# A change to a kernel

A Trainium2 kernel in raw Bass. Each change is traced through the code before it is run; then its result is given, and at the end why.

## The inputs

From the reference program:

~~~python
kernel_name = 'mk_sandwich_d4_jaxref_r4_fef1c5'
~~~

The reference program's inputs, by name, type and shape:

~~~text
L0_attn_x: float32 [8, 512, 256]
L0_attn_norm1_w: float32 [256]
L0_attn_norm2_w: float32 [256]
L0_attn_conv_w: float32 [256, 4]
L0_attn_conv_b: float32 [256]
L0_attn_wq: float32 [256, 256]
L0_attn_wk: float32 [256, 256]
L0_attn_wv: float32 [256, 256]
L0_attn_wb: float32 [256, 16]
L0_attn_wa: float32 [256, 16]
L0_attn_wo: float32 [256, 256]
L0_attn_wg: float32 [256, 691]
L0_attn_wu: float32 [256, 691]
L0_attn_wd: float32 [691, 256]
L0_ffn_router_w: float32 [256, 16]
L0_ffn_wg_r: float32 [16, 256, 64]
L0_ffn_wu_r: float32 [16, 256, 64]
L0_ffn_wd_r: float32 [16, 64, 256]
L0_ffn_wg_s: float32 [2, 256, 128]
L0_ffn_wu_s: float32 [2, 256, 128]
L0_ffn_wd_s: float32 [2, 128, 256]
L1_attn_fw_in_w: float32 [1024, 256]
L1_attn_fw_conv_w: float32 [512, 1, 4]
L1_attn_fw_conv_b: float32 [512]
L1_attn_fw_xproj_w: float32 [48, 512]
L1_attn_fw_dt_w: float32 [512, 16]
L1_attn_fw_dt_b: float32 [512]
L1_attn_fw_Alog: float32 [512, 16]
L1_attn_fw_Dp: float32 [512]
L1_attn_fw_out_w: float32 [256, 512]
L1_attn_bw_in_w: float32 [1024, 256]
L1_attn_bw_conv_w: float32 [512, 1, 4]
L1_attn_bw_conv_b: float32 [512]
L1_attn_bw_xproj_w: float32 [48, 512]
L1_attn_bw_dt_w: float32 [512, 16]
L1_attn_bw_dt_b: float32 [512]
L1_attn_bw_Alog: float32 [512, 16]
L1_attn_bw_Dp: float32 [512]
L1_attn_bw_out_w: float32 [256, 512]
L1_attn_proj_w: float32 [256, 512]
L1_attn_proj_b: float32 [256]
L1_attn_ln_w: float32 [256]
L1_attn_ln_b: float32 [256]
L1_ffn_router_w: float32 [8, 256]
L1_ffn_w1: float32 [8, 512, 256]
L1_ffn_w2: float32 [8, 256, 512]
L2_attn_W_hash: float32 [256, 16]
L2_attn_W_q: float32 [256, 256]
L2_attn_b_q: float32 [256]
L2_attn_W_v: float32 [256, 256]
L2_attn_b_v: float32 [256]
L2_attn_W_o: float32 [256, 256]
L2_attn_b_o: float32 [256]
L2_ffn_CB: float32 [256, 256]
L2_ffn_SCB: float32 [256]
L2_ffn_bias: float32 [256]
L3_attn_w_attn: float32 [256, 768]
L3_attn_w_proj: float32 [256, 256]
L3_attn_decay_raw: float32 [16]
L3_ffn_w_freq_real: float32 [256, 256]
L3_ffn_w_freq_imag: float32 [256, 256]
L3_ffn_bias: float32 [256]
~~~

## The kernel

This version passes the check below. Parts that the changes do not touch are left out, as marked.

~~~python
from contextlib import ExitStack
import numpy as np
import concourse.bass as bass
from concourse import mybir
F32 = mybir.dt.float32
BF16 = mybir.dt.bfloat16
I32 = mybir.dt.int32
U32 = mybir.dt.uint32
ALU = mybir.AluOpType
ACT = mybir.ActivationFunctionType
AX = mybir.AxisListType
P = 128
BATCH, SEQ, DIM = 8, 512, 256
TPB = SEQ // P
NT = BATCH * TPB
KC = DIM // P
# ... lines 17 to 21 left out
    def mark(self, ins):
        self.n += 1
        return ins.then_inc(self.sem, 1)
# ... lines 25 to 27 left out
    def link(self, ins):
        self.mark(ins)
        self.wait()
# ... lines 31 to 52 left out
        sb = lambda name, shape, dt=F32: ctx.enter_context(nc.sbuf_tensor(name, shape, dt))
        self.X = sb("X", [P, NT, DIM])
        self.ident = sb("ident", [P, P])
        self.ident_bf = sb("ident_bf", [P, P], BF16)
# ... lines 57 to 68 left out
    chain.mark(dve.scalar_tensor_tensor(out=y, in0=t, scalar=1.5, in1=y, op0=ALU.subtract, op1=ALU.mult))
# ... lines 70 to 77 left out
def norm_stage(dve, chain, core, tiles, stage, eps=LN_EPS):
# ... lines 79 to 100 left out
        last = dve.tensor_scalar(xn[:, j, :], tiles[j], core.mv[:, j, 0:1], core.rs[:, 0, j:j + 1], ALU.subtract, ALU.mult)
# ... lines 102 to 105 left out
def back_stage(dve, chain, core, b, y, stage, y_read=None):
# ... lines 107 to 111 left out
        last = dve.tensor_scalar(core.tmp[:, j, :], y[:, j, :], core.mv[:, j, 0:1], core.rs[:, 0, j:j + 1],
                                 ALU.subtract, ALU.mult)
# ... lines 114 to 121 left out
def back(dve, chain, core, b, y, y_read=None):
# ... lines 123 to 133 left out
    core.first_loaded, core.x_loaded = (ctx.enter_context(nc.semaphore(n)) for n in ("first_loaded", "x_loaded"))
# ... lines 135 to 151 left out
def epilogue(core, out_dram, rows=range(BATCH)):
# ... lines 153 to 163 left out
    HEADS, HD = 16, 16
    QK = 2 * DIM
    with ExitStack() as ctx:
        sb = lambda n, shape, dt=F32: ctx.enter_context(nc.sbuf_tensor(f"{name}_{n}", shape, dt))
# ... lines 168 to 179 left out
        pt = ps("pt", [P, KC, SEQ])
        pq = ps("pq", [P, 2, 2, SEQ])
        loaded, consts = sem("loaded"), sem("consts")
        xn_ready, turned, xs_ready, conv_ready, xc_ready = (sem(n) for n in ("xn_ready", "turned", "xs_ready", "conv_ready", "xc_ready"))
        tile_ready, tile_read, qk_ready, sq_ready, qk_done = (sem(n) for n in ("tile_ready", "tile_read", "qk_ready", "sq_ready", "qk_done"))
        chain_dve = sem("chain_dve")
        block = sem.block()
# ... lines 187 to 199 left out
            def row(b, last=False, more=True):
                pe.wait_ge(xc_ready, b + 1)
                for j in range(TPB):
                    wait_from(pe, tile_read, 3 * (TPB * b + j - 1))
                    for half, (lo, hi) in enumerate(((0, QK), (QK, 3 * DIM + 2 * HEADS))):
                        for k in range(KC):
                            done = pe.matmul(pq[:, j % 2, half, 0:hi - lo], xc[:, k, j * P:(j + 1) * P], w[:, k, lo:hi],
                                             start=k == 0, stop=k == KC - 1)
                    done.then_inc(tile_ready, 1)
                    if j == 1 and not last:
                        turn_input(b + 1)
# ... lines 211 to 249 left out
            def row(b):
                pool.wait_ge(qk_ready, TPB * (b + 1))
                wait_from(pool, qk_done, b)
                own = qkv[:, :, 0:2 * HD, bass.ds(HEADS * b, HEADS)]
                pool.tensor_tensor(sq[:, :, :, :], own, own, ALU.mult).then_inc(sq_ready, 1)
# ... lines 255 to 300 left out
            def row(b, last=False, more=True):
                if not last:
                    convolve(b + 1)
                lengths(b)
                if more:
                    dve.wait_ge(turned, b + 2)
                    front_rms(b + 2)
                chain.restart()
# ... lines 309 to 326 left out
    HEADS, HD = 16, 16
    SPANS = SEQ // P
    GROUPS = 3 * HD // 4
# ... lines 330 to 333 left out
        sb = lambda n, shape, dt=F32: ctx.enter_context(nc.sbuf_tensor(f"{name}_{n}", shape, dt))
# ... lines 335 to 348 left out
        block = sem.block()
# ... lines 350 to 468 left out
    HEADS, HD = 16, 16
    I = wg_dram.shape[1]
# ... lines 471 to 473 left out
        sb = lambda n, shape, dt=F32: ctx.enter_context(nc.sbuf_tensor(f"{name}_{n}", shape, dt))
# ... lines 475 to 478 left out
        oT = sb("oT", [P, KC, SEQ])
# ... lines 480 to 483 left out
        wo, wg, wu = sb("wo", [P, KC, DIM]), sb("wg", [P, KC, I]), sb("wu", [P, KC, I])
        wd, nw = sb("wd", [P, NB, DIM]), sb("nw", [P, KC])
        sq = sb("sq", [P, TPB])
        pt = ps("pt", [P, KC, SEQ])
        pgu = ps("pgu", [P, 2, 2, SEQ])
        py = ps("py", [P, TPB, DIM])
        loaded = sem("loaded")
        os_ready, o_sent, oT_ready, mix_ready, hn_ready, hn_sent, hnT_ready = (
            sem(n) for n in ("os_ready", "o_sent", "oT_ready", "mix_ready", "hn_ready", "hn_sent", "hnT_ready"))
        gu_ready, silu_ready, mid_ready, y_ready, y_read, chain_dve = (
            sem(n) for n in ("gu_ready", "silu_ready", "mid_ready", "y_ready", "y_read", "chain_dve"))
        block = sem.block()
# ... lines 496 to 504 left out
        LOADS = 16 * (4 + NB)
        @block.gpsimd
        def _(pool):
            def row(b):
                wait_from(pool, o_sent, b)
                pool.tensor_copy(os[:, :, :].rearrange("p j (h e) -> p j h e", e=HD),
                                 o[:, :, :, bass.ds(HEADS * b, HEADS)].rearrange("p j e h -> p j h e")).then_inc(os_ready, 1)
# ... lines 512 to 576 left out
            def row(b, p, first=False, last=False, more=True):
                for m in range(NB):
                    act.wait_ge(gu_ready, NB * b + m + 1)
                    wait_from(act, mid_ready, NB * b + m - 1)
                    act.activation(act_g[0:sizes[m], m % 2, :], pgu[0:sizes[m], m % 2, 0, :], ACT.Silu).then_inc(silu_ready, 1)
                    if m == AT_OUTPUTS and not last:
                        copy_outputs(b + 1)
                    if m == AT_NORMALISED and not last:
                        copy_normalised(b + 1, 1 - p)
# ... lines 586 to 654 left out
def wait_from(eng, sem, value):
    if not isinstance(value, int) or value > 0:
        eng.wait_ge(sem, value)
# ... lines 658 to 662 left out
    AT_TURN, AT_LOGITS, AT_WEIGHTS = 3, 5, 7
    name = "moe0"
    with ExitStack() as ctx:
        sb = lambda n, shape, dt=F32: ctx.enter_context(nc.sbuf_tensor(f"{name}_{n}", shape, dt))
# ... lines 667 to 675 left out
        prob = sb("prob", [P, TPB, E])
        total = sb("total", [P, 4, TPB])
        best = sb("best", [P, TPB, 8])
        at = sb("at", [P, TPB, 8], U32)
# ... lines 680 to 689 left out
        py = ps("py", [P, TPB, DIM])
        router_loaded, loaded, consts = sem("router_loaded"), sem("loaded"), sem("consts")
        xn_ready, turned, xT_ready = sem("xn_ready"), sem("turned"), sem("xT_ready")
# ... lines 693 to 696 left out
        block = sem.block()
# ... lines 698 to 786 left out
            def row(b, p, first=False, last=False, more=True):
                for m in range(NB):
                    act.wait_ge(gu_ready, NB * b + m + 1)
                    wait_from(act, h_ready, NB * b + m - 1)
                    act.activation(act_g[:, m % 2, :], pgu[:, m % 2, 0, :], ACT.Silu).then_inc(silu_ready, 1)
                    if last:
                        continue
                    if 0 <= m - AT_TURN < KC:
                        copy_input(b + 1, 1 - p, m - AT_TURN)
                    if m == AT_LOGITS + 1:
                        exps(b + 1)
                    if m == AT_WEIGHTS:
                        copy_weights(b + 1, 1 - p)
# ... lines 800 to 862 left out
def mamba_direction(core, name, flipped, c_dram, part_dram, w, proj_dram, post=None):
# ... lines 864 to 866 left out
    R = w["dt_w"].shape[0]
# ... lines 868 to 873 left out
    RING = 4
# ... lines 875 to 883 left out
        sb = lambda n, shape, dt=F32: ctx.enter_context(nc.sbuf_tensor(f"{name}_{n}", shape, dt))
# ... lines 885 to 890 left out
        pick = sb("pick", [P, N, P], BF16)
# ... lines 892 to 907 left out
        py = ps("py", [P, 2, SEQ])
        pw = ps("pw", [P, 2, SEQ])
        loaded, late_loaded, consts = sem("loaded"), sem("late_loaded"), sem("consts")
# ... lines 911 to 919 left out
        block = sem.block()
        LOADS, LATE_LOADS = 16 * 6, 16 * (4 + (3 if post else 0))
# ... lines 922 to 943 left out
            def row(b):
                sp.wait_ge(c_stored, 16 * (b + 1))
                for s in range(STEPS):
                    q = s % NQ
                    wait_from(sp, hc_ready, STEPS * b + s - RING + 1)
                    sp.dma_start(Cs[:, s % RING, :, :], c_dram[b % 2, Q * q:Q * q + Q, :].rearrange("(a n) t -> a (n t)", a=1)
                                 .broadcast_to([P, Q * SEQ])).then_inc(c_loaded[s % RING], 16)
                    if s == 18 and b + 1 < BATCH:
                        store_c(b + 1)
                    if s == 6 and post and b > 0:
                        fetch(b - 1)
                    if s == 26 and not post and b > 0:
                        store(b - 1)
# ... lines 957 to 1168 left out
            def row(b, p, first=False, last=False, more=True):
                for s in range(STEPS):
                    if s + AHEAD < STEPS:
                        decay(b, p, s + AHEAD)
                    elif not last:
                        decay(b + 1, 1 - p, s + AHEAD - STEPS)
                    if s == ACT_AT["xT"] and not first:
                        tail(b - 1, 1 - p, last)
                    if not last:
                        head(b + 1, 1 - p, s)
                chain.restart()
# ... lines 1180 to 1270 left out
            def normalise(b, stage):
                if stage == 0:
                    wait_from(dve, turned, b)
                    wait_from(dve, proj_ready, 2 * (b - 2))
                front_stage(dve, chain, core, b, xn, xn_ready, stage)
# ... lines 1276 to 1368 left out
def rows_in_pairs(eng, row):
    row(0, 0, first=True)
    with eng.Fori(0, (BATCH - 4) // 2) as pair:
        row(pair * 2 + 1, 1)
        row(pair * 2 + 2, 0)
    row(BATCH - 3, 1)
    row(BATCH - 2, 0, more=False)
    row(BATCH - 1, 1, last=True, more=False)
# ... lines 1377 to 1380 left out
    part = nc.dram_tensor("part", (P, NT, DIM), F32, kind="Internal").ap()
    mamba_direction(core, "fw", False, c_rows[0], part, fw, proj_w[0:DIM, :])
    mamba_direction(core, "bw", True, c_rows[1], part, bw, proj_w[DIM:2 * DIM, :], (proj_b, ln_w, ln_b))
def expert_mlp_layer(core, router_dram, w1_dram, w2_dram):
    nc = core.nc
    E, _, H = w1_dram.shape
    HC = H // P
    UP = E * HC
    AT_TURN, AT_LOGITS = 3, 4
    name = "moe1"
    with ExitStack() as ctx:
        sb = lambda n, shape, dt=F32: ctx.enter_context(nc.sbuf_tensor(f"{name}_{n}", shape, dt))
        ps = lambda n, shape: ctx.enter_context(nc.psum_tensor(f"{name}_{n}", shape, F32))
# ... lines 1394 to 1401 left out
        at = sb("at", [P, TPB, 8], U32)
# ... lines 1403 to 1410 left out
        pt = ps("pt", [P, KC, SEQ])
        ph = ps("ph", [P, 2, SEQ])
        py = ps("py", [P, 2, TPB, DIM])
        loaded, consts = sem("loaded"), sem("consts")
        w_loaded = [sem(f"w_loaded{e}") for e in range(2)]
        xn_ready, turned, xT_ready = sem("xn_ready"), sem("turned"), sem("xT_ready")
        logits_ready, gap_ready, exps_ready = sem("logits_ready"), sem("gap_ready"), sem("exps_ready")
        up_ready, h_ready, y_ready, y_read, chain_dve = sem("up_ready"), sem("h_ready"), sem("y_ready"), sem("y_read"), sem("chain_dve")
        block = sem.block()
# ... lines 1420 to 1488 left out
            def row(b, p, first=False, last=False, more=True):
                for e in range(E):
                    wait_from(act, y_ready, E * b + e - 1)
                    for c in range(HC):
                        act.wait_ge(up_ready, UP * b + HC * e + c + 1)
                        act.activation(hT[:, e % 2, c, :], ph[:, c % 2, :], ACT.Gelu).then_inc(h_ready, 1)
                    if e == AT_TURN and not last:
                        copy_input(b + 1, 1 - p)
                    if e == AT_LOGITS + 1 and not last:
                        exp_gap(b + 1)
# ... lines 1499 to 1502 left out
        def _(dve):
# ... lines 1504 to 1518 left out
            def weigh(b, p):
                dve.wait_ge(exps_ready, b + 1)
                chain.link(dve.tensor_scalar(gap[:, 2, :], gap[:, 1, :], 1.0, None, ALU.add))
                chain.link(dve.reciprocal(share[:, 0, :], gap[:, 2, :]))
                chain.link(dve.tensor_tensor(share[:, 1, :], gap[:, 1, :], share[:, 0, :], ALU.mult))
                for i, to in enumerate((gate[:, p], second)):
                    for j in range(TPB):
                        chain.mark(dve.tensor_scalar(to[:, j, :], number[:, :], atf[:, j, i:i + 1], share[:, i, j:j + 1],
                                                     ALU.is_equal, ALU.mult))
                chain.wait()
                chain.link(dve.tensor_tensor(gate[:, p, :, :], gate[:, p, :, :], second[:, :, :], ALU.add))
            def row(b, p, first=False, last=False, more=True):
                for e in range(E):
                    dve.wait_ge(y_ready, E * b + e + 1)
                    for j in range(TPB):
# ... lines 1534 to 1536 left out
                        else:
                            ins = dve.scalar_tensor_tensor(out=acc[:, j, :], in0=py[:, e % 2, j, :], scalar=g, in1=acc[:, j, :],
# ... lines 1539 to 1552 left out
def bucket_attention_layer(core, hash_dram, wq_dram, bq_dram, wv_dram, bv_dram, wo_dram, bo_dram, limits_dram):
    nc = core.nc
    name = "lsh"
    HEADS, HD = 8, 32
    SPAN = P // HEADS
    BIG = 1e30
    SCALE = float(np.float32(1.0) / np.sqrt(HD).astype(np.float32))
    UNITS = HEADS * TPB
# ... lines 1561 to 1565 left out
    AT_BACK, AT_FRONT, AT_HOT = 25, 5, UNITS - 1
    def compared_by(slot):
        return min(UNITS, slot + min(slot, 2))
    def rounds_of(first=False, last=False, more=True, tail=False):
# ... lines 1570 to 1583 left out
        kind, part = ROUNDS[SLOT_OF_ROUND.index(slot)]
        present = rounds_of(first, last, more, tail)
        if (kind, part) not in present:
# ... lines 1587 to 1598 left out
    with ExitStack() as ctx:
        sb = lambda n, shape, dt=F32: ctx.enter_context(nc.sbuf_tensor(f"{name}_{n}", shape, dt))
        ps = lambda n, shape: ctx.enter_context(nc.psum_tensor(f"{name}_{n}", shape, F32))
        wh, wq, wv, wo = sb("wh", [P, KC, 2 * HEADS]), sb("wq", [P, KC, DIM]), sb("wv", [P, KC, DIM]), sb("wo", [P, KC, DIM])
# ... lines 1603 to 1609 left out
        stack = sb("stack", [P, 2, 2, HEADS, SEQ], BF16)
# ... lines 1611 to 1616 left out
        before = sb("before", [P, 2, SEQ], BF16)
# ... lines 1618 to 1622 left out
        top = sb("top", [P, 4, 2])
        prob = sb("prob", [P, 4, SEQ])
        probT = sb("probT", [P, 2, TPB, P])
        total, recip = sb("total", [P, 2, TPB, HEADS]), sb("recip", [P, TPB, HEADS])
        o, oT = sb("o", [P, TPB, DIM]), sb("oT", [P, KC, SEQ])
        y = core.tmp
        ranks, spare = ps("ranks", [P, SEQ]), ps("spare", [P, SEQ])
        pscore = ps("pscore", [P, 2, SEQ])
        pturn, pout = ps("pturn", [P, 2, TPB, P]), ps("pout", [P, TPB, DIM])
# ... lines 1632 to 1638 left out
        parts_dram = nc.dram_tensor("lsh_query_parts", (3, HEADS, HD, SEQ), BF16, kind="Internal").ap()
        LOADS = 16 * 8
        CONSTS = 3 + HEADS
        block = sem.block()
# ... lines 1643 to 1710 left out
        def _(pe):
            def long_step(kind, part, p, step):
                if kind == "q":
                    return pe.matmul(spare[:, :], wq[:, step, part * P:(part + 1) * P], xT[:, p, step, :], start=step == 0, stop=step == 1)
                at = (2 * part + step) * P
# ... lines 1716 to 1760 left out
            def scores(b, p, n):
# ... lines 1762 to 1769 left out
                own = slice(i * P, (i + 1) * P)
# ... lines 1771 to 1779 left out
            def weigh(b, p, n):
                h, i = n // TPB, n % TPB
                pe.wait_ge(s.copied, UNITS * b + n + 1)
                if n in (0, 2):
                    wait_from(pe, s.o_ready, 2 * (b - 1) + n // 2 + 1)
                for j in range(TPB):
                    last = pe.matmul(pout[:, i, h * HD:(h + 1) * HD], probT[:, n % 2, j, :], v[:, p, j, h * HD:(h + 1) * HD],
                                     start=j == 0, stop=j == TPB - 1)
                last.then_inc(s.pv_ready, 1)
            def row(b, p, first=False, last=False, more=True, tail=False):
                for n in range(UNITS if not tail else SLOTS_IN_TAIL):
                    old = lambda lag: (b, p, n - lag) if n >= lag else (b - 1, 1 - p, n - lag + UNITS)
                    if not tail:
                        scores(b, p, n)
                    if (n >= 3 or not first) and not (tail and n >= 3):
                        at, _, unit = old(3)
# ... lines 1796 to 1816 left out
        def _(act):
# ... lines 1818 to 1831 left out
            def exps(b, p, n):
# ... lines 1833 to 1835 left out
                act.activation(prob[:, n % 4, :], pscore[:, n % 2, :], ACT.Exp, bias=top[:, n % 4, 1:2], scale=SCALE,
                               accum_out=total[:, p, i, h:h + 1]).then_inc(s.exp_ready, 1)
# ... lines 1838 to 1841 left out
            def row(b, p, first=False, last=False, more=True, tail=False):
                for n in range(UNITS if not tail else SLOTS_IN_TAIL + 1):
                    if not tail:
                        exps(b, p, n)
                    if (n >= 3 or not first) and not (tail and n >= 3):
                        copy_turned(*((b, n - 3) if n >= 3 else (b - 1, n - 3 + UNITS)))
                    for which in rounds_in(n - 1, b, p, first, last, more, tail):
                        take_spare(*which)
# ... lines 1850 to 1854 left out
        def _(dve):
# ... lines 1856 to 1872 left out
            def compare(b, p, n):
                h, j = n // TPB, n % TPB
                own, edge = angle[:, p, j, h:h + 1], (j + 1) * P
# ... lines 1876 to 1891 left out
            def largest(b, n):
                dve.wait_ge(s.score_ready, UNITS * b + n + 1)
                chain.link(dve.reduce_max(top[:, n % 4, 0:1], pscore[:, n % 2, :], AX.X))
                dve.tensor_scalar(top[:, n % 4, 1:2], top[:, n % 4, 0:1], -SCALE, None, ALU.mult).then_inc(s.top_ready, 1)
            def divide(b, p):
                dve.wait_ge(s.pv_ready, UNITS * (b + 1))
# ... lines 1898 to 1922 left out
            dve.wait_ge(s.loaded, LOADS)
            dve.wait_ge(s.consts, CONSTS)
            for number, (kind, part, b) in enumerate(ROUNDS_AHEAD):
                take_spare(number, kind, part, b, b)
                if (kind, b) == ("hash", 0):
                    front(dve, chain, core, 1, xn, s.xn_ready)
            for n in range(UNITS):
                compare(0, 0, n)
            heat(0, 0)
# ... lines 1932 to 1958 stand in the diff
        stack = sb("stack", [P, 2, HEADS, SEQ], BF16)
# ... lines 1960 to 1992 stand in the diff
                    sp.dma_start(parts_dram[part].rearrange("(c h) d t -> (h d) c t", c=QKC), parts[:, part, :, :]
                                 ).then_inc(s.parts_stored, 16)
                sp.wait_ge(s.parts_stored, 48 * (b + 1))
                for half, done in enumerate((s.early_loaded, s.late_loaded)):
                    wait_from(sp, s.score_ready, UNITS * b - (UNITS // 2 if half == 0 else 0))
                    heads = slice(half * HEADS // 2, (half + 1) * HEADS // 2)
                    for side in range(2):
                        for row, part in enumerate(SIDES[side]):
                            src = parts_dram[part, side * HEADS:(side + 1) * HEADS][heads]
                            sp.dma_start(stack[row * HD:(row + 1) * HD, side, heads, :], src.rearrange("h d t -> d h t")).then_inc(done, 16)
        @block.gpsimd
        def _(pool):
# ... lines 2005 to 2016 stand in the diff
                    wait_from(pool, s.parts_stored, 48 * b)
                    pool.tensor_copy(parts[:, 1, c, :], rest[:, c % 2, :]).then_inc(s.parts_mid, 1)
                    pool.wait_ge(s.parts_mid, QKC * b + c + 1)
                    pool.tensor_tensor(parts[:, 2, c, :], rest[:, c % 2, :], parts[:, 1, c, :], ALU.subtract).then_inc(s.parts_ready, 1)
# ... lines 2021 to 2070 stand in the diff
                if j == TPB - 1:
                    last.then_inc(s.v_sent, 1)
# ... lines 2073 to 2079 stand in the diff
                    pe.wait_ge(s.xT_ready, b + 1)
                if c >= 2 and k == 0:
                    pe.wait_ge(s.rest_ready, QKC * b + c - 1)
                last = pe.matmul(pt[:, c % 2, :], wqk[:, k, c * P:(c + 1) * P], xT[:, k, :], start=k == 0, stop=k == KC - 1)
                if k == KC - 1:
                    last.then_inc(s.qk_ready, 1)
            def slot(b, p, n, first=False, last=False, tail=False):
                old = lambda lag: (b, n - lag) if n >= lag else (b - 1, n - lag + UNITS)
                if not tail:
                    scores(b, n)
                if n >= 3 and not tail or n < 3 and not first:
                    turn(*old(3))
                if n == 2 and not first:
                    turn_sums(b - 1, GROUPS - 1)
# ... lines 2094 to 2110 stand in the diff
                    queries_keys(b + 1, (n - AT_QK) // KC, (n - AT_QK) % KC)
                if not last and AT_V <= n < AT_V + TPB:
                    values(b + 1, n - AT_V)
            turn_input(0)
            pe.wait_ge(s.loaded, LOADS)
# ... lines 2116 to 2130 stand in the diff
        def _(act):
            chain = Chain(act, s.chain_act)
            def copy_input(b):
                act.wait_ge(s.turned, b + 1)
                wait_from(act, s.v_sent, b)
                act.activation(xT[:, :, :], pt[:, :, :], ACT.Copy).then_inc(s.xT_ready, 1)
            def high_parts(b, c):
                act.wait_ge(s.qk_ready, QKC * b + c + 1)
# ... lines 2139 to 2167 stand in the diff
                    exps(b, n)
                if n >= 3 and not tail or n < 3 and not first:
                    copy_turned(*old(3))
                if n == 2 and not first:
                    copy_sums(b - 1, GROUPS - 1)
                if n == 4 and not first:
# ... lines 2174 to 2183 stand in the diff
                    high_parts(b + 1, (n - AT_QK) // KC - 1)
                if not last and n == AT_V + TPB - 1:
                    copy_values(b + 1, 1 - p)
            copy_input(0)
            act.wait_ge(s.loaded, LOADS)
# ... lines 2189 to 2202 stand in the diff
        def _(dve):
# ... lines 2204 to 2251 stand in the diff
                    invert_sums(b - 1, GROUPS - 1)
                if n == 8 and not first:
                    normalise(b - 1, GROUPS - 1)
                if AT_TAKE < n <= AT_TAKE + NORM_STAGES and not first:
# ... lines 2256 to 2265 stand in the diff
                    rests(b + 1, (n - AT_QK) // KC - 1)
# ... lines 2267 to 2278 stand in the diff
def linear_layer(core, name, w_dram, scale_dram, bias_dram, dft=None, out_dram=None):
    nc = core.nc
    with ExitStack() as ctx:
        sb = lambda n, shape, dt=F32: ctx.enter_context(nc.sbuf_tensor(f"{name}_{n}", shape, dt))
        sem = Signals(nc, ctx, name)
        xn = sb("xn", [P, TPB, DIM])
        xT = sb("xT", [P, KC, SEQ])
        w = sb("w", [P, KC, DIM])
        bias = sb("bias", [P, DIM])
        scale = sb("scale", [P, DIM])
# ... lines 2289 to 2293 left out
        pt = ctx.enter_context(nc.psum_tensor(f"{name}_pt", [P, KC, SEQ], F32))
        py = ctx.enter_context(nc.psum_tensor(f"{name}_py", [P, TPB, DIM], F32))
        loaded, w_ready, w_acc = sem("loaded"), sem("w_ready"), sem("w_acc")
        xn_ready, turned, xT_ready, y_ready, y_read = (sem(n) for n in ("xn_ready", "turned", "xT_ready", "y_ready", "y_read"))
# ... lines 2298 to 2300 left out
        block = sem.block()
        @block.sync
        def _(sp):
            sp.dma_start(bias[:, :], row_of(bias_dram).broadcast_to([P, DIM])).then_inc(loaded, 16)
# ... lines 2305 to 2308 left out
            else:
                sp.dma_start(w[:, :, :], w_dram.rearrange("(k p) n -> p k n", p=P)).then_inc(loaded, 16)
                sp.dma_start(scale[:, :], row_of(scale_dram).broadcast_to([P, DIM])).then_inc(loaded, 16)
# ... lines 2312 to 2340 left out
            def row(b):
                pe.wait_ge(xn_ready, b + 1)
                transposes(pe, core, xn, pt, turned)
                pe.wait_ge(xT_ready, b + 1)
                if not (isinstance(b, int) and b == 0):
                    pe.wait_ge(y_read, b)
                for j in range(TPB):
                    for k in range(KC):
                        last = pe.matmul(py[:, j, :], xT[:, k, j * P:(j + 1) * P], w[:, k, :], start=k == 0, stop=k == KC - 1)
                last.then_inc(y_ready, 1)
# ... lines 2351 to 2363 left out
        def _(dve):
# ... lines 2365 to 2374 left out
            def row(b, last):
# ... lines 2376 to 2383 left out
                src = py if dft else y
                dve.tensor_tensor(y[:, :, :], src[:, :, :], bias[:, :].unsqueeze(1).broadcast_to([P, TPB, DIM]),
                                  ALU.add).then_inc(y_read, 1)
# ... lines 2387 to 2394 left out
        core = Core(nc, ctx)
# ... lines 2396 to 2412 left out
    return np.concatenate(flat, axis=1)
def shape_constants():
# ... lines 2415 to 2420 left out
    limits[:, 0:2] = 1e9
    for p in range(P):
        if p % 16 < 8:
            limits[p, 0:2] = 64 * (p % 16), 64 * (p % 16) + 64
        limits[p, 2 + p // 16 % 2] = 1e30
    distance = np.arange(P)[:, None] + (SEQ - P) - np.arange(SEQ)[None, :]
# ... lines 2427 to 2433 stand in the diff
    a = {"x": v["L0_attn_x"]}
    for n in ("conv_w", "conv_b", "norm1_w", "norm2_w", "wo", "wg", "wu", "wd"):
        a["l0a_" + n] = v["L0_attn_" + n]
    a["l0a_wqkvba"] = np.concatenate([v["L0_attn_" + n] for n in ("wq", "wk", "wv", "wb", "wa")], axis=1)
    a["l0f_router"] = v["L0_ffn_router_w"]
    a["l0f_wg"] = side_by_side(v["L0_ffn_wg_r"], v["L0_ffn_wg_s"])
# ... lines 2440 to 2477 left out
~~~

## The check

Each version is built for the chip and then run in the instruction-level simulator with its race detector on. The run must end, and the outputs must be finite and agree with the reference within bounds. A version can fail by a data race, a semaphore race, a deadlock, NaN or inf, wrong values, a read of memory that it has not written, or a refusal by the build. The simulator fills memory that was never written with NaN and refuses most reads of bytes that still belong to an earlier tile.

## Change 1, to the kernel above

~~~diff
--- before.py
+++ after.py
@@ -1932,27 +1932,35 @@
             chain.restart()
             rows_in_pairs(dve, row)
             row(BATCH, 0, tail=True)
+def rows_in_order(row):
+    for b in range(BATCH):
+        row(b, b % 2, first=b == 0, last=b == BATCH - 1, more=b < BATCH - 2)
 def decay_attention_layer(core, wqk_dram, wv_dram, wo_dram, decay_dram, log_dist_dram, pick_dram):
     nc = core.nc
     name = "causal"
     HEADS, HD, ROOM = 16, 16, 32
-    GROUPS = HEADS * ROOM // P
+    GROUPS, QUADS = 2, P // ROOM
+    PER_GROUP = HEADS // GROUPS
     SIDES = ((0, 0, 1, 1, 0, 2, 1, 2), (0, 1, 0, 1, 2, 0, 2, 1))
     QKC = 2 * DIM // P
-    BIG = 1e30
+    BIG, LARGEST = 1e30, 3e38
     UNITS = HEADS * TPB
-    AT_Y, AT_TAKE, AT_FRONT, AT_TURN, AT_QK, AT_V = 9, 17, 25, 38, 40, 53
-    scale_of = lambda chunk: 0.25 if chunk < DIM // P else 1.0
+    BLOCKS = UNITS // QUADS
+    RING = 3
+    AT_SUMS, AT_NORMAL, AT_Y, AT_TAKE, AT_FRONT, AT_TURN, AT_QK, AT_V = 33, 40, 9, 14, 25, 41, 43, 54
+    def unit(n):
+        block, r = n // QUADS, n % QUADS
+        return block // (2 * TPB) * PER_GROUP + 2 * r + block // TPB % 2, block % TPB
+    scale_of = lambda chunk: -0.25 if chunk < DIM // P else 1.0
     with ExitStack() as ctx:
         sb = lambda n, shape, dt=F32: ctx.enter_context(nc.sbuf_tensor(f"{name}_{n}", shape, dt))
         ps = lambda n, shape: ctx.enter_context(nc.psum_tensor(f"{name}_{n}", shape, F32))
-        wqk, wv, wo = sb("wqk", [P, KC, 2 * DIM]), sb("wv", [P, KC, DIM]), sb("wo", [P, GROUPS, DIM])
+        wqk, wv, wo = sb("wqk", [P, KC, 2 * DIM]), sb("wv", [P, KC, DIM]), sb("wo", [P, KC, DIM])
         log_dist = sb("log_dist", [P, SEQ])
         soft = sb("soft", [P, 5, HEADS])
         far = sb("far", [P, HEADS, SEQ])
-        pick = sb("pick", [4, P])
+        pick = sb("pick", [PER_GROUP, P])
         after = sb("after", [P, P])
-        after_bf = sb("after_bf", [P, P], BF16)
         xn, xT = sb("xn", [P, TPB, DIM]), sb("xT", [P, KC, SEQ])
         rest = sb("rest", [P, 2, SEQ])
         parts = sb("parts", [P, 3, QKC, SEQ], BF16)
@@ -1960,33 +1968,29 @@
         v = sb("v", [P, 2, TPB, HEADS, ROOM])
         top = sb("top", [P, 4])
         prob = sb("prob", [P, 4, SEQ])
-        probT = sb("probT", [P, 4, TPB, SEQ])
+        probT = sb("probT", [P, RING, QUADS, TPB, P])
         total = sb("total", [P, 2, TPB, HEADS])
-        recipT = sb("recipT", [4, SEQ])
+        recipT = sb("recipT", [PER_GROUP, SEQ])
         recip = sb("recip", [P, SEQ])
         oT = sb("oT", [P, GROUPS, SEQ])
         y = core.tmp
         pt, pscore = ps("pt", [P, 2, SEQ]), ps("pscore", [P, 2, SEQ])
         pturn, pout = ps("pturn", [P, 2, TPB, P]), ps("pout", [P, 2, SEQ])
-        names = ("loaded wo_loaded consts far_ready xn_ready turned xT_ready qk_ready high_ready rest_ready parts_mid parts_ready parts_stored early_loaded "
-                 "late_loaded score_ready top_ready exp_ready prob_ready turned_p copied pv_ready sums_ready recipT_sent recipT_ready "
+        names = ("loaded consts soft_sent soft_ready logs_ready far_ready xn_ready turned xT_ready qk_ready high_ready rest_ready parts_mid parts_ready parts_stored early_loaded "
+                 "late_loaded score_ready top_ready exp_ready turned_p copied pv_ready sums_ready recipT_sent recipT_ready "
                  "recip_sent recip_ready oT_ready y_ready y_taken v_sent v_ready chain_dve chain_act").split()
         sem = Signals(nc, ctx, name)
         s = type("Semaphores", (), {n: sem(n) for n in names})
         parts_dram = nc.dram_tensor("qk_parts", (3, 2 * HEADS, HD, SEQ), BF16, kind="Internal").ap()
-        LOADS = 16 * 5
+        LOADS = 16 * 6
         block = sem.block()
         @block.sync
         def _(sp):
-            for dst, src in ((wqk, wqk_dram), (wv, wv_dram)):
+            for dst, src in ((wqk, wqk_dram), (wv, wv_dram), (wo, wo_dram)):
                 sp.dma_start(dst[:, :, :], src.rearrange("(k p) n -> p k n", p=P)).then_inc(s.loaded, 16)
             sp.dma_start(log_dist[:, :], log_dist_dram).then_inc(s.loaded, 16)
             sp.dma_start(soft[:, 0, :], row_of(decay_dram).broadcast_to([P, HEADS])).then_inc(s.loaded, 16)
             sp.dma_start(pick[:, :], pick_dram).then_inc(s.loaded, 16)
-            sp.wait_ge(s.consts, 4)
-            for h in range(HEADS):
-                at = h % 4 * ROOM
-                sp.dma_start(wo[at:at + HD, h // 4, :], wo_dram[h * HD:(h + 1) * HD, :]).then_inc(s.wo_loaded, 16)
             for b in range(BATCH):
                 sp.wait_ge(s.parts_ready, QKC * (b + 1))
                 for part in range(3):
@@ -2005,12 +2009,12 @@
             pool.memset(after[:, :], 0.0).then_inc(s.consts, 1)
             pool.memset(v[:, :, :, :, :], 0.0).then_inc(s.consts, 1)
             pool.wait_ge(s.consts, 2)
-            pool.memset(v[:, :, :, :, HD:HD + 1], 1.0).then_inc(s.consts, 1)
-            pool.memset(wo[:, :, :], 0.0).then_inc(s.consts, 1)
-            pool.affine_select(out=after[:, :], in_=after[:, :], compare_op=ALU.is_ge, fill=-BIG, base=0,
+            pool.affine_select(out=after[:, :], in_=after[:, :], compare_op=ALU.is_ge, fill=BIG, base=0,
                                pattern=[[-1, P]], channel_multiplier=1).then_inc(s.consts, 1)
-            pool.wait_ge(s.consts, 5)
-            pool.tensor_copy(after_bf[:, :], after[:, :]).then_inc(s.consts, 1)
+            pool.wait_ge(s.consts, 3)
+            pool.wait_ge(s.logs_ready, HEADS)
+            edge = far[:, :, SEQ - P:]
+            pool.tensor_tensor(edge, edge, after[:, :].unsqueeze(1).broadcast_to([P, HEADS, P]), ALU.add).then_inc(s.far_ready, 1)
             for b in range(BATCH):
                 for c in range(QKC):
                     pool.wait_ge(s.rest_ready, QKC * b + c + 1)
@@ -2021,50 +2025,54 @@
         @block.tensor
         def _(pe):
             def scores(b, n):
-                h, i = n // TPB, n % TPB
+                h, i = unit(n)
                 width = (i + 1) * P
                 if n == 0:
                     pe.wait_ge(s.early_loaded, 16 * 16 * (b + 1))
                 if n == UNITS // 2:
                     pe.wait_ge(s.late_loaded, 16 * 16 * (b + 1))
-                wait_from(pe, s.exp_ready, UNITS * b + n - 1)
-                pe.matmul(pscore[:, n % 2, 0:width], stack[:, 0, h, i * P:width], stack[:, 1, h, 0:width], start=True, stop=True)
-                pe.matmul(pscore[:, n % 2, i * P:width], core.ident_bf[:, :], after_bf[:, :], start=False, stop=True,
-                          skip_group_check=True).then_inc(s.score_ready, 1)
+                wait_from(pe, s.top_ready, UNITS * b + n - 1)
+                pe.matmul(pscore[:, n % 2, 0:width], stack[:, 0, h, i * P:width], stack[:, 1, h, 0:width], start=True, stop=True
+                          ).then_inc(s.score_ready, 1)
             def turn(b, n):
-                pe.wait_ge(s.prob_ready, UNITS * b + n + 1)
+                pe.wait_ge(s.exp_ready, UNITS * b + n + 1)
                 wait_from(pe, s.copied, UNITS * b + n - 1)
-                for j in range(n % TPB + 1):
+                for j in range(unit(n)[1] + 1):
                     last = pe.transpose(pturn[:, n % 2, j, :], prob[:, n % 4, j * P:(j + 1) * P], core.ident[:, :])
                 last.then_inc(s.turned_p, 1)
-            def weigh(b, p, h, j):
+            def weigh(b, p, block, j):
+                g, e, i = block // (2 * TPB), block // TPB % 2, block % TPB
+                if j > i:
+                    return
                 if j == 0:
-                    pe.wait_ge(s.copied, UNITS * b + TPB * (h + 1))
-                if h == 0 and j == 0:
+                    pe.wait_ge(s.copied, UNITS * b + QUADS * (block + 1))
+                if block == 0 and j == 0:
                     pe.wait_ge(s.v_ready, b + 1)
-                g, at = h // 4, h % 4 * ROOM
-                if h % 4 == 0 and j == 0:
+                if block % (2 * TPB) == 0 and j == 0:
                     wait_from(pe, s.oT_ready, GROUPS * b + g - 1)
-                last = pe.matmul(pout[at:at + ROOM, g % 2, j * P:], v[:, p, j, h, :], probT[:, h % 4, j, j * P:],
-                                 start=j == 0, stop=True, skip_group_check=True)
-                if j == TPB - 1:
+                for r in range(QUADS):
+                    last = pe.matmul(pout[r * ROOM:(r + 1) * ROOM, g, i * P:(i + 1) * P], v[:, p, j, g * PER_GROUP + 2 * r + e, :],
+                                     probT[:, (BLOCKS * b + block) % RING, r, j, :], start=e == i == j == 0, stop=e == 1 and j == i, skip_group_check=True)
+                if j == i:
                     last.then_inc(s.pv_ready, 1)
             def turn_sums(b, g):
                 pe.wait_ge(s.sums_ready, GROUPS * b + g + 1)
                 for i in range(TPB):
-                    last = pe.transpose(pt[0:4, 0, i * P:(i + 1) * P], total[:, 1, i, 4 * g:4 * g + 4], core.ident[:, :])
+                    last = pe.transpose(pt[0:PER_GROUP, 0, i * P:(i + 1) * P], total[:, 1, i, PER_GROUP * g:PER_GROUP * (g + 1)], core.ident[:, :])
                 last.then_inc(s.recipT_sent, 1)
             def spread_sums(b, g):
                 pe.wait_ge(s.recipT_ready, GROUPS * b + g + 1)
                 pe.matmul(pt[:, 1, :], pick[:, :], recipT[:, :], start=True, stop=True).then_inc(s.recip_sent, 1)
-            def project_out(b, j, half):
+            def project_out(b, j):
                 pe.wait_ge(s.oT_ready, GROUPS * (b + 1))
-                for g in range(GROUPS // 2 * half, GROUPS // 2 * (half + 1)):
+                for g in range(GROUPS):
                     last = pe.matmul(pt[:, j // 2, j % 2 * DIM:(j % 2 + 1) * DIM], oT[:, g, j * P:(j + 1) * P], wo[:, g, :],
                                      start=g == 0, stop=g == GROUPS - 1)
-                if j == TPB - 1 and half == 1:
+                if j == TPB - 1:
                     last.then_inc(s.y_ready, 1)
             def values(b, j):
+                if j == 0:
+                    pe.wait_ge(s.rest_ready, QKC * (b + 1))
                 for k in range(KC):
                     last = pe.matmul(pt[:, j // 2, j % 2 * DIM:(j % 2 + 1) * DIM], xT[:, k, j * P:(j + 1) * P], wv[:, k, :],
                                      start=k == 0, stop=k == KC - 1)
@@ -2073,7 +2081,7 @@
             def turn_input(b):
                 pe.wait_ge(s.xn_ready, b + 1)
                 if not isinstance(b, int) or b > 0:
-                    pe.wait_ge(s.recip_ready, GROUPS * (b - 1) + 2)
+                    pe.wait_ge(s.recip_ready, GROUPS * (b - 1) + 1)
                 transposes(pe, core, xn, pt, s.turned)
             def queries_keys(b, c, k):
                 if c == 0 and k == 0:
@@ -2094,17 +2102,17 @@
                 if n == 3 and not first:
                     spread_sums(b - 1, GROUPS - 1)
                 if n < 8 and not first:
-                    weigh(b - 1, 1 - p, HEADS - 2 + n // TPB, n % TPB)
-                if AT_Y <= n < AT_Y + 2 * TPB and not first:
-                    project_out(b - 1, (n - AT_Y) // 2, (n - AT_Y) % 2)
+                    weigh(b - 1, 1 - p, BLOCKS - 2 + n // QUADS, n % QUADS)
+                if AT_Y <= n < AT_Y + TPB and not first:
+                    project_out(b - 1, n - AT_Y)
                 if tail:
                     return
                 if n >= 8:
-                    weigh(b, p, (n - 8) // TPB, n % TPB)
-                if n >= 18 and (n - 18) % 16 == 0:
-                    turn_sums(b, (n - 18) // 16)
-                if n >= 19 and (n - 19) % 16 == 0:
-                    spread_sums(b, (n - 19) // 16)
+                    weigh(b, p, (n - 8) // QUADS, n % QUADS)
+                if n == AT_SUMS + 1:
+                    turn_sums(b, 0)
+                if n == AT_SUMS + 2:
+                    spread_sums(b, 0)
                 if not last and n == AT_TURN:
                     turn_input(b + 1)
                 if not last and AT_QK <= n < AT_QK + KC * QKC:
@@ -2116,15 +2124,12 @@
             for c in range(QKC):
                 for k in range(KC):
                     queries_keys(0, c, k)
-            pe.wait_ge(s.rest_ready, QKC)
             for j in range(TPB):
                 values(0, j)
-            pe.wait_ge(s.consts, 6)
-            pe.wait_ge(s.wo_loaded, 16 * HEADS)
             def row(b, p, first=False, last=False, more=True):
                 for n in range(UNITS):
                     slot(b, p, n, first, last)
-            rows_in_pairs(pe, row)
+            rows_in_order(row)
             for n in range(AT_TAKE):
                 slot(BATCH, 0, n, tail=True)
         @block.scalar
@@ -2139,29 +2144,32 @@
                 wait_from(act, s.parts_stored, 48 * b)
                 act.activation(parts[:, 0, c, :], pt[:, c % 2, :], ACT.Copy, scale=scale_of(c)).then_inc(s.high_ready, 1)
             def exps(b, n):
-                width = (n % TPB + 1) * P
+                h, i = unit(n)
+                part = prob[:, n % 4, 0:(i + 1) * P]
                 act.wait_ge(s.top_ready, UNITS * b + n + 1)
-                wait_from(act, s.turned_p, UNITS * b + n - 3)
-                act.activation(prob[:, n % 4, 0:width], pscore[:, n % 2, 0:width], ACT.Exp,
-                               bias=top[:, n % 4:n % 4 + 1]).then_inc(s.exp_ready, 1)
+                act.activation(part, part, ACT.Exp, bias=top[:, n % 4:n % 4 + 1], scale=-1.0, accum_out=total[:, 0, i, h:h + 1]
+                               ).then_inc(s.exp_ready, 1)
             def copy_turned(b, n):
-                h, i = n // TPB, n % TPB
+                block, r, i = n // QUADS, n % QUADS, unit(n)[1]
                 act.wait_ge(s.turned_p, UNITS * b + n + 1)
-                if i == 0:
-                    wait_from(act, s.pv_ready, HEADS * b + h - 3)
-                act.activation(probT[:, h % 4, 0:i + 1, i * P:(i + 1) * P], pturn[:, n % 2, 0:i + 1, :], ACT.Copy).then_inc(s.copied, 1)
+                if r == 0:
+                    wait_from(act, s.pv_ready, BLOCKS * b + block - RING + 1)
+                act.activation(probT[:, (BLOCKS * b + block) % RING, r, 0:i + 1, :], pturn[:, n % 2, 0:i + 1, :], ACT.Copy).then_inc(s.copied, 1)
             def copy_sums(b, g):
                 act.wait_ge(s.recipT_sent, GROUPS * b + g + 1)
-                act.activation(recipT[:, :], pt[0:4, 0, :], ACT.Copy).then_inc(s.recipT_ready, 1)
+                act.activation(recipT[:, :], pt[0:PER_GROUP, 0, :], ACT.Copy).then_inc(s.recipT_ready, 1)
             def copy_spread(b, g):
                 act.wait_ge(s.recip_sent, GROUPS * b + g + 1)
                 wait_from(act, s.oT_ready, GROUPS * b + g)
                 act.activation(recip[:, :], pt[:, 1, :], ACT.Copy).then_inc(s.recip_ready, 1)
             def copy_values(b, p):
                 act.wait_ge(s.v_sent, b + 1)
-                wait_from(act, s.pv_ready, HEADS * (b - 1))
-                act.activation(v[:, p, :, :, 0:HD], pt[:, :, :].rearrange("p a (j h e) -> p (a j) h e", j=2, e=HD), ACT.Copy
-                               ).then_inc(s.v_ready, 1)
+                wait_from(act, s.pv_ready, BLOCKS * (b - 1))
+                dst = v[:, p, :, :, :].rearrange("p t (q two) r -> p t q two r", two=2)
+                src = pt[:, :, :].rearrange("p a (j q two e) -> p (a j) q two e", j=2, two=2, e=HD)
+                for e in range(2):
+                    last = act.activation(dst[:, :, :, e, e * HD:(e + 1) * HD], src[:, :, :, e, :], ACT.Copy)
+                last.then_inc(s.v_ready, 1)
             def slot(b, p, n, first=False, last=False, tail=False):
                 old = lambda lag: (b, n - lag) if n >= lag else (b - 1, n - lag + UNITS)
                 if not tail:
@@ -2174,10 +2182,10 @@
                     copy_spread(b - 1, GROUPS - 1)
                 if tail:
                     return
-                if n >= 18 and (n - 18) % 16 == 0:
-                    copy_sums(b, (n - 18) // 16)
-                if n >= 20 and (n - 20) % 16 == 0:
-                    copy_spread(b, (n - 20) // 16)
+                if n == AT_SUMS + 1:
+                    copy_sums(b, 0)
+                if n == AT_SUMS + 3:
+                    copy_spread(b, 0)
                 if not last and n == AT_TURN:
                     copy_input(b + 1)
                 if not last and AT_QK < n <= AT_QK + KC * QKC and (n - AT_QK) % KC == 0:
@@ -2189,14 +2197,18 @@
             chain.link(act.activation(soft[:, 1, :], soft[:, 0, :], ACT.Abs))
             chain.link(act.activation(soft[:, 2, :], soft[:, 1, :], ACT.Exp, scale=-1.0))
             chain.link(act.activation(soft[:, 3, :], soft[:, 2, :], ACT.Identity, bias=1.0))
-            act.activation(soft[:, 4, :], soft[:, 3, :], ACT.Ln).then_inc(s.far_ready, 1)
+            act.activation(soft[:, 4, :], soft[:, 3, :], ACT.Ln).then_inc(s.soft_sent, 1)
+            act.wait_ge(s.soft_ready, 1)
+            for h in range(HEADS):
+                act.activation(far[:, h, :], log_dist[:, :], ACT.Ln, bias=1.0, scale=soft[:, 0, h:h + 1]).then_inc(s.logs_ready, 1)
             for c in range(QKC):
                 high_parts(0, c)
+            act.wait_ge(s.consts, 2)
             copy_values(0, 0)
             def row(b, p, first=False, last=False, more=True):
                 for n in range(UNITS):
                     slot(b, p, n, first, last)
-            rows_in_pairs(act, row)
+            rows_in_order(row)
             for n in range(AT_TAKE):
                 slot(BATCH, 0, n, tail=True)
         @block.vector
@@ -2204,48 +2216,43 @@
             chain = Chain(dve, s.chain_dve)
             front(dve, chain, core, 0, xn, s.xn_ready)
             dve.wait_ge(s.loaded, LOADS)
-            dve.wait_ge(s.far_ready, 1)
+            dve.wait_ge(s.soft_sent, 1)
             chain.link(dve.scalar_tensor_tensor(out=soft[:, 3, :], in0=soft[:, 3, :], scalar=1.0, in1=soft[:, 2, :],
                                                 op0=ALU.subtract, op1=ALU.subtract))
             chain.link(dve.tensor_tensor(soft[:, 4, :], soft[:, 4, :], soft[:, 3, :], ALU.subtract))
-            chain.link(dve.scalar_tensor_tensor(out=soft[:, 0, :], in0=soft[:, 0, :], scalar=0.0, in1=soft[:, 4, :],
-                                                op0=ALU.max, op1=ALU.add))
-            for h in range(HEADS):
-                chain.mark(dve.tensor_scalar(far[:, h, :], log_dist[:, :], soft[:, 0, h:h + 1], 1.0, ALU.mult, ALU.add))
+            dve.scalar_tensor_tensor(out=soft[:, 0, :], in0=soft[:, 0, :], scalar=0.0, in1=soft[:, 4, :],
+                                     op0=ALU.max, op1=ALU.add).then_inc(s.soft_ready, 1)
             def rests(b, c):
                 dve.wait_ge(s.high_ready, QKC * b + c + 1)
                 wait_from(dve, s.parts_ready, QKC * b + c - 1)
                 dve.scalar_tensor_tensor(out=rest[:, c % 2, :], in0=pt[:, c % 2, :], scalar=scale_of(c), in1=parts[:, 0, c, :],
                                          op0=ALU.mult, op1=ALU.subtract).then_inc(s.rest_ready, 1)
-            def largest(b, n):
-                width = (n % TPB + 1) * P
+            def decayed(b, n):
+                h, i = unit(n)
+                width = (i + 1) * P
                 dve.wait_ge(s.score_ready, UNITS * b + n + 1)
-                dve.reduce_max(top[:, n % 4:n % 4 + 1], pscore[:, n % 2, 0:width], AX.X, negate=True).then_inc(s.top_ready, 1)
-            def decayed(b, n):
-                h, i = n // TPB, n % TPB
-                dve.wait_ge(s.exp_ready, UNITS * b + n + 1)
-                part = prob[:, n % 4, 0:(i + 1) * P]
-                dve.scalar_tensor_tensor(out=part, in0=part, scalar=1.0, in1=far[:, h, (TPB - 1 - i) * P:],
-                                         op0=ALU.mult, op1=ALU.mult, accum_out=total[:, 0, i, h:h + 1]).then_inc(s.prob_ready, 1)
+                wait_from(dve, s.turned_p, UNITS * b + n - 3)
+                dve.wait_ge(s.far_ready, 1)
+                dve.tensor_tensor_reduce(out=prob[:, n % 4, 0:width], in0=far[:, h, SEQ - width:], in1=pscore[:, n % 2, 0:width],
+                                         scale=1.0, scalar=LARGEST, op0=ALU.add, op1=ALU.min,
+                                         accum_out=top[:, n % 4:n % 4 + 1]).then_inc(s.top_ready, 1)
             def invert_sums(b, g):
-                dve.wait_ge(s.prob_ready, UNITS * b + 16 * (g + 1))
-                dve.reciprocal(total[:, 1, :, 4 * g:4 * g + 4], total[:, 0, :, 4 * g:4 * g + 4]).then_inc(s.sums_ready, 1)
+                dve.wait_ge(s.exp_ready, UNITS * b + UNITS // GROUPS * (g + 1))
+                own = slice(PER_GROUP * g, PER_GROUP * (g + 1))
+                dve.reciprocal(total[:, 1, :, own], total[:, 0, :, own]).then_inc(s.sums_ready, 1)
             def normalise(b, g):
                 dve.wait_ge(s.recip_ready, GROUPS * b + g + 1)
-                dve.wait_ge(s.pv_ready, HEADS * b + 4 * (g + 1))
+                dve.wait_ge(s.pv_ready, BLOCKS * b + 2 * TPB * (g + 1))
                 if g == 0:
                     wait_from(dve, s.y_ready, b)
-                dve.tensor_tensor(oT[:, g, :], pout[:, g % 2, :], recip[:, :], ALU.mult).then_inc(s.oT_ready, 1)
+                dve.tensor_tensor(oT[:, g, :], pout[:, g, :], recip[:, :], ALU.mult).then_inc(s.oT_ready, 1)
             def take_y(b):
                 dve.wait_ge(s.y_ready, b + 1)
                 dve.tensor_copy(y[:, :, :], pt[:, :, :].rearrange("p a (j n) -> p (a j) n", j=2)).then_inc(s.y_taken, 1)
                 dve.wait_ge(s.y_taken, b + 1)
             def slot(b, p, n, first=False, last=False, tail=False):
-                old = lambda lag: (b, n - lag) if n >= lag else (b - 1, n - lag + UNITS)
                 if not tail:
-                    largest(b, n)
-                if n >= 1 and not tail or n < 1 and not first:
-                    decayed(*old(1))
+                    decayed(b, n)
                 if n == AT_TAKE and not first:
                     take_y(b - 1)
                 if n == 1 and not first:
@@ -2256,10 +2263,10 @@
                     back_stage(dve, chain, core, b - 1, y, n - AT_TAKE - 1)
                 if tail:
                     return
-                if n >= 17 and (n - 17) % 16 == 0:
-                    invert_sums(b, (n - 17) // 16)
-                if n >= 24 and (n - 24) % 16 == 0:
-                    normalise(b, (n - 24) // 16)
+                if n == AT_SUMS:
+                    invert_sums(b, 0)
+                if n == AT_NORMAL:
+                    normalise(b, 0)
                 if not last and AT_FRONT <= n < AT_FRONT + NORM_STAGES:
                     front_stage(dve, chain, core, b + 1, xn, s.xn_ready, n - AT_FRONT)
                 if not last and AT_QK < n <= AT_QK + KC * QKC and (n - AT_QK) % KC == 0:
@@ -2267,12 +2274,11 @@
             for c in range(QKC):
                 rests(0, c)
             chain.wait()
-            chain.link(dve.reciprocal(far[:, :, :], far[:, :, :]))
             def row(b, p, first=False, last=False, more=True):
                 for n in range(UNITS):
                     slot(b, p, n, first, last)
                 chain.restart()
-            rows_in_pairs(dve, row)
+            rows_in_order(row)
             for n in range(AT_TAKE + NORM_STAGES + 1):
                 slot(BATCH, 0, n, tail=True)
             chain.wait()
@@ -2427,7 +2433,7 @@
     n = np.arange(DIM)
     turn = 2 * np.pi * (np.outer(n, n) % DIM) / DIM
     return {"l0f_spread": spread, "l2a_limits": limits,
-            "l3a_pick": np.kron(np.eye(4), np.ones((1, 32))).astype(np.float32),
+            "l3a_pick": np.kron(np.eye(8), np.ones((1, 16))).astype(np.float32),
             "l3a_log_dist": np.log1p(np.maximum(distance, 0)).astype(np.float32),
             "l3f_cos": np.cos(turn).astype(np.float32), "l3f_sin": np.sin(turn).astype(np.float32)}
 def laid_out(v):
~~~

### Trace

1. The diff, in order.
- `rows_in_order` replaces `rows_in_pairs` on PE, ACT and DVE; `b` becomes a plain integer.
- Constants: GROUPS 4→2, QUADS 4, PER_GROUP 8, BLOCKS 16, RING 3, new slots, `unit(n)`, query scale -0.25.
- Buffers: `wo` [P,KC,DIM], `pick` [8,P], `probT` [P,3,4,4,P], `recipT` [8,SEQ]; `after_bf` removed.
- Semaphores: `soft_sent`, `soft_ready`, `logs_ready` added; `wo_loaded`, `prob_ready` removed. LOADS is 96.
- Pool: no ones column and no `wo` memset; BIG is added into the edge of `far`.
- PE: no mask matmul; new `weigh`, sums and projection.
- ACT: `exps` in place on `prob` with a sum, Ln into `far`, two-part `copy_values`.
- DVE: `decayed` becomes one `tensor_tensor_reduce` from PSUM.
- Host `l3a_pick`: kron(eye(8), ones(1,16)), [8,128].

2. Loads. `wqk, wv, wo, log_dist, soft, pick` are six DMAs, 96 = LOADS. PE, ACT and DVE each wait for `loaded` at LOADS before their first use. No code still waits on `wo_loaded` or on `consts` 4 or 6. SBUF shrinks: `probT` 32768→24576 bytes, `wo` 4096→2048, `oT` 8192→4096.

3. Setup order. ACT ends its chain with `soft_sent`; DVE waits for 1, links two ops and increments `soft_ready`. ACT waits for that and issues 16 Ln ops, each incrementing `logs_ready`. Pool waits for `consts` 3 and `logs_ready` 16, then adds `after` and raises `far_ready`. DVE waits `far_ready` 1 before reading `far`. Is there a cycle? The DVE work before `soft_ready` is `front` and three small ops, none depending on `high_parts`. Pool's later `rest_ready` waits come after the add. No cycle.

4. ACT's `wait_ge(s.consts, 2)` before `copy_values(0, 0)`: can the third increment stand in for the v memset? `affine_select` is behind Pool's own wait for 2, so both memsets are complete. The zeros of `v` for both p are in place.

5. Mathematics. `scale_of` gives -0.25 for c<2, and both high part and rest use it, so pscore = -score. `far` = ln(1 + softplus·log_dist), with 1e30 where p-k<0, in the last 128 columns. With i=0 the slice is 384:512, the diagonal; with i=3 it is 0:512, its last 128 again diagonal. The minimum m of x = far-score goes to `top`; `exp(-x + m)` is at most 1. This equals exp(score)/(1+...), as the reciprocal formerly gave. Masked entries are 0 and 3e38 is finite. No NaN arises.

6. Operands. `tensor_tensor_reduce` has in0 in SBUF and one PSUM tensor; the PSUM page of the Trainium skill permits only one PSUM tensor input, which holds. Its output is fp32 in SBUF. Pool touches only SBUF. Nothing printed conflicts with op0 add and op1 min.

7. Scores ring. Unit n writes `pscore[n%2]` after `top_ready` ≥ 64b+n-1, the count reached by unit n-2, whose sole reader is now `decayed`. `prob[n%4]` is rewritten after `turned_p` ≥ 64b+n-3, the turn of unit n-4. That turn waited for `exp_ready`, so `top[n%4]` is free too. `turn` waits `exp_ready` n+1, after the in-place write.

8. `unit(n)`: n=0..3 gives heads 0,2,4,6 with i=0; n=16 gives head 1; n=31 gives (7,3); n=32 gives (8,0); n=63 gives (15,3). Heads 0 to 7 fill the first half, so `early_loaded`, `late_loaded` and the sync reload thresholds 64b-32 and 64b still match.

9. `probT` ring. At r==0 of block k, ACT waits for `pv_ready` 16b+k-2, meaning block k-3 is weighed. `pv_ready` rises once per block, at j==i, even with the early return. Block k is copied at slots 4k+3..4k+6 and weighed at 4k+8..4k+11; block k-3 is weighed by slot 4k-1. Blocks 14 and 15 run in slots 0 to 7 of the next row with b-1, and the ring index 16b+k is continuous. It needs an integer b, which `rows_in_order` supplies. No deadlock.

10. Does `start=e == i == j == 0` lose sums? For group g block 0 starts once per quadrant r, clearing the whole 2 KiB bank × that quadrant. Blocks with i=1..3, e=0, j=0 find clear bits and overwrite; j>0 adds. e=1 blocks add, with the other half of their 32 v columns zero. The next start in this bank waits `oT_ready` 2b+g-1, the count of normalise(b-1,g). The PSUM page's first idiom is met, since all these pieces in one quadrant use disjoint columns or intentionally add.

11. Placement. Output row 32r+16e+d of group g is channel 128g+32r+16e+d, which is head·16+d with head 8g+2r+e. That matches `wo` as "(k p) n", and `pick` row 2r+e covers rows 16(2r+e)..+15. `copy_values` writes `dst[:, :, :, e, e*HD:(e+1)*HD]` from `(a j) q two e`: 4·8·16 = 512 columns for each ACTIVATE. Each operand keeps at most three free dims. The second ACTIVATE carries `v_ready`; ACT is strict FIFO per the ScalarE queue statement in the PSUM page.

12. Could sums be overwritten? `exps(b,0)` rewrites a group 0 total read by `invert_sums(b-1,0)` at DVE slot 33, which precedes the `top_ready` increment it waits on. Group 1 is read at slot 1 and rewritten from slot 32. `invert_sums` waits `exp_ready` 64b+32 or 64b+64, all needed units.

13. `pt` timeline. Slots 2 and 3: sums, spread; slots 9..12: projection after `oT_ready` 2b; take_y at 14; turn_sums at 34 behind `sums_ready`, issued after take_y. Spread is at 35, copy at 36; turn_input at 41 waits `recip_ready` 2b+1, the copy of group 0. Queries 43..50, rests to 51, values at 54 wait `rest_ready` 4(b+1), copied at 57. Does next row's turn_sums at slot 2 hit `pt` before `copy_values` is done? `invert_sums` waits for all 64 exps, and exps 58..63 follow that copy on ACT. Closed.

14. `normalise(b,0)` at 40 waits `pv_ready` 16b+8; block 7 ends at PE slot 39. PE block 8 at slot 40 uses the other bank. `recip` is rewritten after `oT_ready` 2b+g. `oT[:,0]` is rewritten after `y_ready` b. Tails: PE runs 14 slots, covering 9..12; DVE reaches take_y at 14 and the back stages after it.

15. Every new ring and bank reuse has a matching wait. The riskiest access is the bank-wide single start in `pout`, closed by `start=e == i == j == 0` together with the `oT_ready` wait. What remains is the builder's acceptance of `tensor_tensor_reduce` with min, which no printed line contradicts. The forecast is a pass.

Verdict before the run: it passes the check (chance of passing: 80 in 100).

### Result

The version passed the check. It also gave the right result on a Trainium2 chip.

## Why change 1 passed

A near version failed with a data race:

~~~text
RaceCondition: Single-core race (core 0)
READ(causal_probT) without proper synchronization with prior op WRITE(causal_probT) which is Activation instruction #3018, but this READ is only synchronized with Activation instructions through #3016.
Prior Instruction I-42958 : ACT Activation wait:S[causal_pv_ready]>=R[Activation_tmp_42955] out=[dt.float32@causal_probT_set:[[6144, 128], [1, 128]]] in=[dt.float32@causal_pturn_set:[[1024, 128], [1, 128]], 0, 1, 0] func=ActivationFunctionType.Copy  update:S[causal_copied]++1
[cut]
~~~

From that version to this one (the hunks that bear on the fault; 2 others are left out):

~~~diff
--- before.py
+++ after.py
@@ -1933,4 +1933,7 @@
             rows_in_pairs(dve, row)
             row(BATCH, 0, tail=True)
+def rows_in_order(row):
+    for b in range(BATCH):
+        row(b, b % 2, first=b == 0, last=b == BATCH - 1, more=b < BATCH - 2)
 def decay_attention_layer(core, wqk_dram, wv_dram, wo_dram, decay_dram, log_dist_dram, pick_dram):
     nc = core.nc
@@ -2050,5 +2053,5 @@
                 for r in range(QUADS):
                     last = pe.matmul(pout[r * ROOM:(r + 1) * ROOM, g, i * P:(i + 1) * P], v[:, p, j, g * PER_GROUP + 2 * r + e, :],
-                                     probT[:, block % RING, r, j, :], start=e == 0 and j == 0, stop=e == 1 and j == i, skip_group_check=True)
+                                     probT[:, (BLOCKS * b + block) % RING, r, j, :], start=e == i == j == 0, stop=e == 1 and j == i, skip_group_check=True)
                 if j == i:
                     last.then_inc(s.pv_ready, 1)
@@ -2127,5 +2130,5 @@
                 for n in range(UNITS):
                     slot(b, p, n, first, last)
-            rows_in_pairs(pe, row)
+            rows_in_order(row)
             for n in range(AT_TAKE):
                 slot(BATCH, 0, n, tail=True)
@@ -2152,5 +2155,5 @@
                 if r == 0:
                     wait_from(act, s.pv_ready, BLOCKS * b + block - RING + 1)
-                act.activation(probT[:, block % RING, r, 0:i + 1, :], pturn[:, n % 2, 0:i + 1, :], ACT.Copy).then_inc(s.copied, 1)
+                act.activation(probT[:, (BLOCKS * b + block) % RING, r, 0:i + 1, :], pturn[:, n % 2, 0:i + 1, :], ACT.Copy).then_inc(s.copied, 1)
             def copy_sums(b, g):
                 act.wait_ge(s.recipT_sent, GROUPS * b + g + 1)
@@ -2206,5 +2209,5 @@
                 for n in range(UNITS):
                     slot(b, p, n, first, last)
-            rows_in_pairs(act, row)
+            rows_in_order(row)
             for n in range(AT_TAKE):
                 slot(BATCH, 0, n, tail=True)
~~~

The weak place is `probT`: a ring of 3 for 16 blocks a row. ACT refills a slot after `wait_from(act, s.pv_ready, BLOCKS * b + block - RING + 1)`, which proves only that the block three earlier was weighed. That is enough only if the slot number runs on across rows.

The near version used `block % RING`. Block 15 used slot 0, and so did block 0 of the next row. That copy waits for 16b-2, so blocks 14 and 15 may still be unread. The message shows an ACT Copy waiting on `causal_pv_ready`, writing `probT` at offset 0, while the read is synchronized only through #3016. The pair is likely the copy of unit 0 of a new row (#3018) against the weighing of block 15; the message does not print the read's block.

`(BLOCKS * b + block) % RING` on both sides keeps the distance at three, and `rows_in_order` supplies the integer `b` that this index is worked out from. The deciding rule, that a slot's reuse must be covered by its wait, comes from the code and the message.

The same diff changes `start=e == 0 and j == 0` to `start=e == i == j == 0`. By the PSUM page, the old starts at i=1..3 clear the bank's bits, so the e=1 blocks for i=0..2 would overwrite the e=0 sums. That fault was not run separately.

The trace in hindsight. Step 9 decided it: it recounted `pv_ready` at 16b+k-2, tied it to block k-3 and noted that the continuous ring index needs an integer `b`. Step 10 closed the other real risk, the single start per bank and quadrant. One number is off: step 13 counts by row `b`, where slot 54 calls `values(b + 1, 0)`, so that wait is `rest_ready` 4(b+2), not 4(b+1); its conclusion stands. The result settles the doubt left in step 15, the builder's acceptance of `tensor_tensor_reduce` with min; step 6 had only found nothing printed against it. The reported chip run also gave the right result. Step 15 ranks the single start as riskiest, while the near run failed first on the ring that step 9 closed.

To carry over. When a ring's length does not divide the number of blocks per row, check that writer and reader both index it by the running count that the reuse wait uses, above all for the last block of one row and the first of the next.
